# A change to a kernel

A Trainium2 kernel in raw Bass. Each change is traced through the code before it is run; then its result is given, and at the end why.

## The inputs

The reference program's inputs, by name, type and shape:

~~~text
x: float32 [3125, 256]
src: int32 [50000]
dst: int32 [50000]
L0_gnn_W: float32 [256, 256]
L0_gnn_b: float32 [256]
L1_gnn_Wq: float32 [256, 256]
L1_gnn_bq: float32 [256]
L1_gnn_Wk: float32 [256, 256]
L1_gnn_bk: float32 [256]
L1_gnn_Wv: float32 [256, 256]
L1_gnn_bv: float32 [256]
L1_gnn_Wskip: float32 [256, 256]
L1_gnn_bskip: float32 [256]
L1_gnn_Wgate: float32 [1, 768]
L1_gnn_bgate: float32 [1]
L1_gnn_ln_w: float32 [256]
L1_gnn_ln_b: float32 [256]
L1_gnn_prelu_a: float32 []
L2_gnn_weight: float32 [256, 256]
L2_gnn_attn_l: float32 [4, 64]
L2_gnn_attn_r: float32 [4, 64]
L3_gnn_W1: float32 [256, 256]
L3_gnn_b1: float32 [256]
L3_gnn_W2: float32 [256, 256]
L3_gnn_b2: float32 [256]
~~~

## The kernel

This version passes the check below. Parts that the changes do not touch are left out, as marked.

~~~python
from contextlib import ExitStack
import concourse.bass as bass
from concourse import mybir
F32 = mybir.dt.float32
BF16 = mybir.dt.bfloat16
I32 = mybir.dt.int32
ALU = mybir.AluOpType
ACT = mybir.ActivationFunctionType
X_AXIS = mybir.AxisListType.X
P = 128
N = 3125
E = 50000
D = 256
H = 4
HD = D // H
NT = 26
USED = -(-N // P)
TAIL = N - (USED - 1) * P
ROWS = 392
PAD_ROW = ROWS - 1
PAD_DST = 1 << 20
NW = 416
WG = 104
GRP = 8
RING = 2 * GRP
ITER = NW // RING
AW = D + 2 * H
BIG = 1.0e30
EPS = 1e-5
NPAIR = NT // 2
TABLES = 4
SW = D + 1
def gnn_kernel(nc, x, edges, edges_t, w_all, w_l2, bias, attn, wgate, scalars, out):
    ctx = ExitStack()
    with ctx:
        def sb(name, shape, dt=F32):
            return ctx.enter_context(nc.sbuf_tensor(name, shape, dt))
        def sem(name):
            return ctx.enter_context(nc.semaphore(name))
        def table(name, width):
            return nc.dram_tensor(name, [NT * P, width], F32).ap()
        y0_table = table("y0_table", D)
        q_table = table("q_table", D)
        v_table = table("v_table", D)
        l2_table = table("l2_table", AW)
        al_table = table("al_table", H)
        sums = [nc.dram_tensor(f"sums{n}", [NT * P + P, SW], F32).ap() for n in range(TABLES)]
        src_rows = nc.dram_tensor("src_rows", [NW, P], F32).ap()
# ... lines 49 to 58 stand in the diff
        wgate_bc = sb("wgate_bc", [P, 3 * D])
        scal_bc = sb("scal_bc", [P, 2])
        stage = sb("stage", [P, 2, D])
        xT = sb("xT", [P, 2, 2, P])
        ident = sb("ident", [P, P])
        ones = sb("ones", [P, P])
        iota_d = sb("iota_d", [P, P])
# ... lines 66 to 82 left out
        srcT = sb("srcT", [P, NW], I32)
        dstl = sb("dstl", [P, NW + GRP])
        idx_stage = sb("idx_stage", [P, 2, GRP], I32)
        l2_idx = sb("l2_idx", [P, 2, USED], I32)
        deg = sb("deg", [P, NT])
# ... lines 88 to 97 stand in the diff
        rstd = sb("rstd", [P, NT])
        small = sb("small", [P, 4, NT])
        ral = sb("ral", [P, NT, H])
        alpha = sb("alpha", [P, NT, H])
        den4 = sb("den4", [P, NT, H])
# ... lines 103 to 106 left out
        tile_row = sb("tile_row", [P, NW])
        spare_row = sb("spare_row", [P, 1])
        def within(tensor, at, shape, dt=F32):
# ... lines 110 to 116 stand in the diff
            sizes.pop(names[0])
            return flat.rearrange(f"p ({' '.join(names)}) -> p {' '.join(names)}", **sizes) if len(names) > 1 else flat
        NB = NW // 32
        rows_f = within(acc[0], 1024, [WG, 4, 2 * P])
        work_i = within(acc[0], 2048, [WG, 4, 2 * P], I32)
        attn_bc = within(acc[0], 3072, [P, 2, D])
# ... lines 123 to 128 stand in the diff
        iota_b = within(ring, 2 * NW, [P, P // 2]).bitcast(BF16)
# ... lines 130 to 147 stand in the diff
        zeros = within(maskT, 0, [P, SW])
        ps = ctx.enter_context(nc.psum_tensor("ps", [P, 8, 512], F32))
        ps_flat = ps[:].rearrange("p b c -> p (b c)")
# ... lines 151 to 158 left out
        got = [sem(f"got{n}") for n in range(RING)]
        const_ready, x_tail, ones_ready = sem("const_ready"), sem("x_tail"), sem("ones_ready")
# ... lines 161 to 165 left out
        l2_logits, l2_exps = sem("l2_logits"), sem("l2_exps")
        y0_ready, qv_ready, ks_ready = sem("y0_ready"), sem("qv_ready"), sem("ks_ready")
        l2_ready, y3_ready, out_ready = sem("l2_ready"), sem("y3_ready"), sem("out_ready")
# ... lines 169 to 177 stand in the diff
        staged = sem("staged")
        turned = sem("turned")
        xT_ready = sem("xT_ready")
# ... lines 181 to 195 stand in the diff
        chunk_used, tri_ready, srcf_ready = sem("chunk_used"), sem("tri_ready"), sem("srcf_ready")
        XW, QV, K, SKIP, L2P, L3P = range(6)
        NGRP = NW // GRP
        GATHERS = [AGG0, SCORE, ATT]
# ... lines 200 to 265 left out
        def _(pool):
            pool.memset(ones[:], 1.0).then_inc(ones_ready, 1)
            pool.memset(zeros, 0.0).then_inc(zeros_ready, 1)
            pool.iota(iota_d[:], pattern=[[1, P]], base=0, channel_multiplier=0,
                      allow_small_or_imprecise_dtypes=True).then_inc(const_ready, 1)
            pool.iota(iota_b, pattern=[[1, P]], base=0, channel_multiplier=0,
                      allow_small_or_imprecise_dtypes=True).then_inc(const_ready, 1)
            pool.memset(zero_b, 0.0).then_inc(const_ready, 1)
            pool.iota(wcol[:], pattern=[[WG, 4]], base=0, channel_multiplier=1,
                      allow_small_or_imprecise_dtypes=True).then_inc(const_ready, 1)
            pool.wait_ge(ones_ready, 1)
            pool.affine_select(out=ident[:], in_=ones[:], compare_op=ALU.is_equal, fill=0.0, base=0,
                               pattern=[[-1, P]], channel_multiplier=1).then_inc(const_ready, 1)
# ... lines 279 to 284 stand in the diff
                                        in_offset=bass.IndirectOffsetOnAxis(ap=jidx[:, g:g + 1], axis=0),
                                        ).then_inc(rows_got, 16)
            pool.wait_ge(meta_ready, 1)
            def gathers(loop, table_ap, free, per_group, later):
                before = GATHERS.index(loop) * NGRP
                with pool.Fori(0, ITER) as i:
                    for half in range(2):
                        pool.wait_ge(free, i * (2 * per_group) + (half * per_group + later))
                        pool.sem_inc(pool_steps, 1)
                        pool.tensor_copy(idx_stage[:, half, :],
                                         srcT[:, bass.ds(i * RING + half * GRP, GRP)]).then_inc(idx_staged, 1)
                        pool.wait_ge(idx_staged, i * 2 + (before + half + 1))
                        pool.sem_inc(pool_steps, 1)
                        for j in range(GRP):
                            slot = half * GRP + j
                            pool.indirect_dma_start(
                                out=ring[:, slot, 0:D], out_offset=None, in_=table_ap,
                                in_offset=bass.IndirectOffsetOnAxis(ap=idx_stage[:, half, j:j + 1], axis=0),
                            ).then_inc(got[slot], 16)
            pool.wait_ge(y0_stored, 16)
            gathers(AGG0, y0_table, summed[AGG0], GRP, GRP)
# ... lines 306 to 312 stand in the diff
                                        in_offset=bass.IndirectOffsetOnAxis(ap=l2_idx[:, 1, t:t + 1], axis=0),
                                        ).then_inc(l2_got, 16)
                pool.indirect_dma_start(out=ral[:, t, :], out_offset=None, in_=al_table,
                                        in_offset=bass.IndirectOffsetOnAxis(ap=l2_idx[:, 0, t:t + 1], axis=0),
                                        ).then_inc(l2_got, 16)
            pool.wait_ge(y3_ready, 1)
            pool.affine_select(out=before_tri, in_=ones[:], compare_op=ALU.is_gt, fill=0.0, base=0,
                               pattern=[[1, P]], channel_multiplier=-1).then_inc(tri_ready, 1)
            pool.wait_ge(cleared, 16 * TABLES)
            with pool.Fori(0, ITER) as i:
                for half in range(2):
                    pool.wait_ge(idx_ready, i * 2 + (half + 1))
                    pool.sem_inc(pool_steps, 1)
                    for j in range(GRP):
                        slot = half * GRP + j
                        n = j % TABLES
                        pool.wait_ge(row_out, i * RING + (4 + slot + 1))
                        pool.sem_inc(pool_steps, 1)
# ... lines 331 to 344 stand in the diff
                with act.Fori(0, NPAIR) as i:
                    for a in range(2):
                        nc.scalar.copy(stage[:, a, :], feat[:, bass.ds(i * 2 + a, 1), :]
                                       .rearrange("p a b -> p (a b)")).then_inc(staged, 1)
                    for a in range(2):
                        act.wait_ge(turned, i * 2 + (base + a + 1))
# ... lines 351 to 379 stand in the diff
                act.wait_ge(var_ready, n)
                nc.scalar.activation(sd[:], mv[:, :, 1], ACT.Sqrt, bias=eps_col[:, 0:1]).then_inc(rooted, 1)
            act.sem_inc(evacuated, 2)
            act.wait_ge(in_x, 32)
            with act.Fori(0, NPAIR) as i:
                for a in range(2):
                    nc.scalar.copy(stage[:, a, :], feat[:, bass.ds(i * 2 + a, 1), :]
                                   .rearrange("p a b -> p (a b)")).then_inc(staged, 1)
                for a in range(2):
                    act.wait_ge(turned, i * 2 + (a + 1))
                    act.wait_ge(projected, i * 2 + (a + 1))
                    nc.scalar.copy(xT[:, a, :, :].rearrange("p k n -> p (k n)"),
                                   ps[:, a, 0:2 * P]).then_inc(xT_ready, 1)
                for a in range(2):
                    act.wait_ge(projected, i * 2 + (a + 3))
                    nc.scalar.copy(aux[:, bass.ds(i * 2 + a, 1), :].rearrange("p a b -> p (a b)"),
                                   ps[:, 2 + a, 0:D]).then_inc(evacuated, 1)
            act.wait_ge(deg_ready, 1)
            nc.scalar.activation(dsq[:], deg[:], ACT.Sqrt, bias=ones[:, 0:1]).then_inc(deg_rooted, 1)
            act.wait_ge(dinv_ready, 1)
            act.wait_ge(evacuated, 2 + NT)
            for t in range(HALF, NT):
                nc.scalar.mul(aux[:, t, :], aux[:, t, :], dinv[:, t:t + 1]).then_inc(y0_ready, 1)
            blocks_out(0, lambda g: turnedT[:, g, :])
# ... lines 404 to 415 stand in the diff
            root(2)
            root(3)
            turn_nodes(L2P, 2)
            act.wait_ge(l2_logits, 1)
            nc.scalar.activation(alpha[:], ral[:], ACT.Exp).then_inc(l2_exps, 1)
            root(4)
            turn_nodes(L3P, 3)
            act.sem_inc(maskT_ready[SPREAD], 2)
            act.sem_inc(row_out, 4)
            with act.Fori(0, ITER) as i:
                for side in range(2):
                    for half in range(2):
                        act.wait_ge(maskT_full[SPREAD], i * 4 + (side * 2 + half + 1))
                        act.wait_ge(row_full, i * RING + side * GRP)
                        nc.scalar.copy(maskT[:, half * 4:half * 4 + 4, :].rearrange("p a b -> p (a b)"),
                                       ps[:, half, :]).then_inc(maskT_ready[SPREAD], 1)
# ... lines 432 to 443 stand in the diff
                base = proj * NT
                with pe.Fori(0, NPAIR) as i:
                    for a in range(2):
                        pe.wait_ge(staged, i * 2 + (base + a + 1))
                        pe.transpose(ps[:, a, 0:P], stage[:, a, 0:P], ident[:])
                        pe.transpose(ps[:, a, P:2 * P], stage[:, a, P:2 * P], ident[:]).then_inc(turned, 1)
                    for a in range(2):
                        pe.wait_ge(xT_ready, i * 2 + (base + a + 1))
                        pe.wait_ge(evacuated, i * 2 + (base + a + 1))
                        pe.matmul(ps[:, 2 + a, 0:n], xT[:, a, 0, :], w[:, 0, c0:c0 + n], start=True, stop=False)
                        pe.matmul(ps[:, 2 + a, 0:n], xT[:, a, 1, :], w[:, 1, c0:c0 + n],
                                  start=False, stop=True).then_inc(projected, 1)
            def turn_blocks(first, src):
                for g in range(NB):
# ... lines 458 to 464 stand in the diff
                    for half in range(2):
# ... lines 466 to 483 stand in the diff
                for j in range(GRP):
                    tr = pe.transpose(ps[:, j // 4, (j % 4) * P:(j % 4 + 1) * P], mask[:, half, j, :], ident[:])
                    if j % 4 == 3:
                        tr.then_inc(maskT_full[loop], 1)
                pe.wait_ge(maskT_ready[loop], i * 4 + (2 * half + 4))
            pe.matmul(ps[:, 7, 0:NT], zero_b, zero_b[:, 0:NT], start=True, stop=False, skip_group_check=True)
            def count(i, group):
                pe.wait_ge(place_ready, i * 4 + (group + 1))
                for j in range(GRP):
                    mm = pe.matmul(ps[:, 7, 0:NT], at_place[:, group, j, :],
# ... lines 494 to 516 left out
            pe.matmul(ps[:, 6, 0:NT], ones[:], deg[:], start=True, stop=True).then_inc(cum_ready, 1)
            pe.wait_ge(diag_ready, 1)
            for g in range(4):
                mm = pe.matmul(ps[:, 6, g * WG:(g + 1) * WG], ones[0:WG, :], tile_diag[:, g, :],
                               start=True, stop=True)
            mm.then_inc(tiles_full, 1)
            pe.wait_ge(rowsf_ready, 1)
            for g in range(4):
                pe.transpose(ps[:, 4, g * WG:(g + 1) * WG], rows_f[:, g, 0:P], ident[0:WG, 0:WG])
                tr = pe.transpose(ps[:, 5, g * WG:(g + 1) * WG], rows_f[:, g, P:2 * P], ident[0:WG, 0:WG])
            tr.then_inc(rowsT_ready, 1)
# ... lines 528 to 536 stand in the diff
            pe.wait_ge(ks_ready, 1)
            pe.sem_inc(k_ready, 4)
            tile_regs = [pe.alloc_register(f"k_tile{j}") for j in range(GRP)]
            with pe.Fori(0, ITER) as i:
                for half in range(2):
# ... lines 542 to 544 left out
                    for j in range(GRP):
                        if j % 2 == 0:
                            pe.wait_ge(scored, i * 8 + (half * 4 + j // 2 + 1))
                        mm = pe.matmul(ps[:, 2 + j // 2, (j % 2) * D:(j % 2 + 1) * D], maskT[:, j, :],
                                       aux[:, bass.ds(tiles[j], 1), :].rearrange("p a b -> p (a b)"),
                                       start=True, stop=True)
                        if j % 2 == 1:
# ... lines 552 to 582 stand in the diff
            pe.wait_ge(y3_ready, 1)
            with pe.Fori(0, ITER) as i:
                for half in range(2):
                    pe.load(tile_regs, tile_i[0:1, bass.ds(i * RING + half * GRP, GRP)])
                    tiles = [pe.snap(r, min_val=0, max_val=NT - 1) for r in tile_regs]
                    pe.wait_ge(mask_ready[SPREAD], i * 2 + (half + 1))
                    pe.wait_ge(same_ready, i * 2 + (half + 1))
                    pe.wait_ge(maskT_ready[SPREAD], i * 4 + (2 * half + 2))
                    for j in range(GRP):
                        mm = pe.matmul(ps[:, j // 4, (j % 4) * P:(j % 4 + 1) * P], mask[:, half, j, :],
# ... lines 593 to 596 left out
                    for j in range(GRP):
                        mm = pe.matmul(ps[:, 6, j:j + 1], earlier[:, j, :], ones[:, 0:1], start=True, stop=True)
# ... lines 599 to 606 left out
        def _(v):
            chain = [0]
            def link(ins):
                chain[0] += 1
                ins.then_inc(dve_seq, 1)
                v.wait_ge(dve_seq, chain[0])
            def bias(n, count=1):
                return bias_bc[:, n * D:(n + count) * D]
# ... lines 615 to 624 stand in the diff
            link(v.tensor_tensor(in_tile, dst_parts[:, 1, :].unsqueeze(2).to_broadcast([P, NW, NT]),
                                 iota_d[:, 0:NT].unsqueeze(1).to_broadcast([P, NW, NT]), ALU.is_equal))
            v.sem_inc(counted, 4)
            with v.Fori(0, NPAIR) as i:
                for group in range(4):
                    v.wait_ge(counted, i * 4 + (group + 1))
                    for j in range(GRP):
                        ins = v.tensor_scalar(at_place[:, group, j, :], iota_b,
                                              dst_parts[:, 0, bass.ds(i * (4 * GRP) + group * GRP + j, 1)],
                                              None, ALU.is_equal)
                    ins.then_inc(place_ready, 1)
# ... lines 636 to 681 left out
            def evacuate(proj, write):
                base = proj * NT
                with v.Fori(0, NPAIR) as i:
                    for a in range(2):
                        v.wait_ge(projected, i * 2 + (base + a + 3))
                        write(a, lambda t: t[:, bass.ds(i * 2 + a, 1), :].rearrange("p a b -> p (a b)")
                              ).then_inc(evacuated, 1)
                v.wait_ge(evacuated, 2 + base + NT)
# ... lines 690 to 703 left out
            def mask_loop(loop, slot_free, per_group, later, group):
                make_mask(loop, 0, slice(0, GRP))
                with v.Fori(0, ITER) as i:
                    for half in range(2):
                        v.wait_ge(slot_free, i * (2 * per_group) + (half * per_group + later))
                        make_mask(loop, 1 - half, bass.ds(i * RING + (half + 1) * GRP, GRP))
                        if group:
                            group(i, half)
# ... lines 712 to 714 left out
            for k in range(2):
                for side in range(2):
                    link(v.tensor_tensor(prod[:, 0, 0:D], w2_sb[:, k, 0:D], attn_bc[:, 1 - side, :], ALU.mult))
                    link(v.tensor_reduce(w2_sb[:, k, D + side * H:D + (side + 1) * H],
                                         prod[:, 0, 0:D].rearrange("p (h d) -> p h d", d=HD), X_AXIS, ALU.add))
            v.wait_ge(y0_ready, HALF + 1)
            v.wait_ge(rows_stored, 16)
            link(v.tensor_copy(acc[0][:, :, 0:D], aux[:]))
            link(v.tensor_copy(key4,
# ... lines 724 to 732 stand in the diff
                v.load(tile_regs, tile_i[0:1, bass.ds(i * RING + half * GRP, GRP)])
                for j in range(GRP):
                    t = v.snap(tile_regs[j], min_val=0, max_val=NT - 1)
                    n = half * GRP + j
                    v.wait_ge(summed[loop], i * RING + (full + n + 1))
                    v.wait_ge(added[loop], i * RING + (free + n - 1))
                    into = acc[j % 2][:, bass.ds(t, 1), 0:width].rearrange("p a b -> p (a b)")
                    v.tensor_tensor(into, into, ps[:, bank(j), 0:width], ALU.add).then_inc(added[loop], 1)
            def aggregate(loop):
                v.sem_inc(added[loop], 8)
                mask_loop(loop, summed[loop], GRP, 2 * GRP,
                          lambda i, half: add_group(loop, i, half, D, RING, 8, lambda j: j))
                v.wait_ge(added[loop], 8 + NW)
            norms = [0]
            def layernorm(src, dst, tiles=NT):
                norms[0] += 1
                for t in range(tiles):
                    ins = v.bn_stats(stats[:, t, :], src[:, t, :])
# ... lines 751 to 779 left out
            def scores(i, half):
                for q in range(4):
                    slot = half * GRP + 2 * q
# ... lines 783 to 787 left out
                    v.tensor_tensor(prod[:, q % 2, :].rearrange("p (a b) -> p a b", a=2),
                                    ps[:, 2 + q, :].rearrange("p (a b) -> p a b", a=2),
                                    ring[:, slot:slot + 2, 0:D],
                                    ALU.mult).then_inc(prod_ready, 1)
                    v.wait_ge(prod_ready, chain_at)
                    v.tensor_reduce(score[:, bass.ds(i * RING + slot, 2), :].rearrange("p a h -> p (a h)"),
                                    prod[:, q % 2, :].rearrange("p (g d) -> p g d", d=HD), X_AXIS,
                                    ALU.add).then_inc(scored, 1)
            v.sem_inc(scored, 4)
# ... lines 797 to 852 stand in the diff
            link(v.tensor_scalar(den4[:], acc[0][:, :, D:D + H], 1e-30, None, ALU.max))
            link(v.reciprocal(den4[:], den4[:]))
            for h in range(H):
                ins = v.tensor_tensor(a0[:, :, h * HD:(h + 1) * HD], a0[:, :, h * HD:(h + 1) * HD],
                                      per_node(den4[:, :, h], HD), ALU.mult)
# ... lines 858 to 965 left out
    rows = np.zeros((ROWS, 2, P), np.int32)
    rows[:, 1, :] = PAD_DST
    for side, name in enumerate(("src", "dst")):
# ... lines 969 to 976 left out
    bias = np.concatenate([f[n] for n in ("L0_gnn_b", "L1_gnn_bq", "L1_gnn_bv", "L1_gnn_bk", "L1_gnn_bskip",
                                          "L1_gnn_ln_w", "L1_gnn_ln_b", "L3_gnn_b1", "L3_gnn_b2")])
# ... lines 979 to 992 left out
~~~

## The check

Each version is built for the chip and then run in the instruction-level simulator with its race detector on. The run must end, and the outputs must be finite and agree with the reference within bounds. A version can fail by a data race, a semaphore race, a deadlock, NaN or inf, wrong values, a read of memory that it has not written, or a refusal by the build. The simulator fills memory that was never written with NaN and refuses most reads of bytes that still belong to an earlier tile.

## Change 1, to the kernel above

~~~diff
--- before.py
+++ after.py
@@ -49,10 +49,10 @@
         feat = sb("feat", [P, NT, D])
         acc = [sb(f"acc{n}", [P, NT, AW]) for n in range(2)]
         aux = sb("aux", [P, NT, D])
-        ring = sb("ring", [P, RING, SW])
+        ring = sb("ring", [P, RING, D + H])
         mask = sb("mask", [P, 2, GRP, P])
         maskT = sb("maskT", [P, GRP, P])
-        ev = sb("ev", [P, GRP, D + H])
+        pairs = sb("pairs", [P, 2 * GRP * P])
         w_sb = sb("w_sb", [P, 2, 7 * D])
         w2_sb = sb("w2_sb", [P, 2, AW])
         bias_bc = sb("bias_bc", [P, 9 * D])
@@ -88,10 +88,12 @@
         dsq = sb("dsq", [P, NT])
         dinv = sb("dinv", [P, NT])
         rcnt = sb("rcnt", [P, NT])
-        reset = sb("reset", [P, NW // 32, P])
+        starts = sb("starts", [P, NW * P // 32 + 1])
+        joined = sb("joined", [P, NW + 1])
+        one_seg = sb("one_seg", [P, NW])
+        lane = sb("lane", [P, 32])
+        same_head = sb("same_head", [P, P])
         score = sb("score", [P, NW, H])
-        mfull = sb("mfull", [P, NW, H])
-        ex_in = sb("ex_in", [P, GRP, H])
         stats = sb("stats", [P, NT, 6])
         mv = sb("mv", [P, NT, 2])
         sd = sb("sd", [P, NT])
@@ -110,7 +112,8 @@
             words = 1
             for n in shape[1:]:
                 words *= n
-            flat = tensor[:].rearrange("p t f -> p (t f)")[0:shape[0], at:at + words]
+            flat = tensor[:] if len(tensor.shape) == 2 else tensor[:].rearrange("p t f -> p (t f)")
+            flat = flat[0:shape[0], at:at + words]
             flat = flat if dt == F32 else flat.bitcast(dt)
             names = "xyz"[:len(shape) - 1]
             sizes = dict(zip(names, shape[1:]))
@@ -123,6 +126,9 @@
         dst_parts_i = within(acc[0], 3584, [P, 2, NW], I32)
         dst_parts = within(acc[0], 4416, [P, 2, NW])
         tile_diag = within(acc[0], 5248, [WG, 4, WG])
+        lane_of = within(acc[0], 5664, [P, 4], I32)
+        lane_of_f = within(acc[0], 5668, [P, 4])
+        lane_row = within(acc[0], 5672, [P, P])
         in_tile = acc[1][:].rearrange("p t f -> p (t f)")[:, 0:NW * NT // 2].bitcast(BF16).rearrange(
             "p (j c) -> p j c", c=NT)
         edge_cols = within(ring, 0, [P, 2, NW], I32)
@@ -130,18 +136,19 @@
         zero_b = within(ring, 2 * NW + P // 2, [P, P // 2]).bitcast(BF16)
         at_place = mask[:].rearrange("p s g d -> p (s g d)").bitcast(BF16).rearrange(
             "p (s g d) -> p s g d", s=4, g=GRP)
-        sel = within(acc[0], 0, [P, NW, H + 1])
-        treset = within(acc[0], 2080, [P, 2, NW])
-        cand = within(acc[0], 2912, [P, H, NW])
-        mfwd = within(acc[0], 4576, [P, H, NW])
         turnedT = within(acc[1], 0, [P, NB, P])
         runT = within(acc[1], 1664, [P, NB, P])
-        last = within(acc[1], 3328, [P, NB, P])
+        ends = within(acc[1], 3328, [P, 2, NB, 32])
+        carry_w = within(acc[1], 4160, [P, NW - 1])
         key4 = within(acc[1], 4992, [P, NW, H])
+        carry = within(acc[0], 0, [P, 2, NW])
+        carried = within(acc[0], 2 * NW, [P, 2, NW])
+        placed = within(acc[0], 4 * NW, [P, 2, NB, 32])
+        carry_in = within(acc[0], 6 * NW, [P, 2, NB])
         tmp64 = within(acc[0], 0, [P, NT, HD])
-        prod = within(ev, 0, [P, 2, 2 * D])
-        same = within(ev, 0, [P, GRP, P])
-        earlier = within(ev, GRP * P, [P, GRP, P])
+        prod = within(pairs, 0, [P, 2, 2 * D])
+        same = within(pairs, 0, [P, GRP, P])
+        earlier = within(pairs, GRP * P, [P, GRP, P])
         src_row = within(w_sb, 0, [P, 2, GRP, P])
         srcf = within(w_sb, 2 * GRP * P, [P, NW + GRP])
         before_tri = within(w_sb, 2 * GRP * P + NW + GRP, [P, P])
@@ -169,9 +176,9 @@
         dinv_ready = sem("dinv_ready")
         place_ready, counted, deg_full = sem("place_ready"), sem("counted"), sem("deg_full")
         diag_ready, tiles_full = sem("diag_ready"), sem("tiles_full")
-        keys_ready, last_ready, seg_ready, m_ready = (sem("keys_ready"), sem("last_ready"),
-                                                      sem("seg_ready"), sem("m_ready"))
-        sums_out = sem("sums_out")
+        keys_ready, ends_ready, ends_spread = sem("keys_ready"), sem("ends_ready"), sem("ends_spread")
+        starts_ready = sem("starts_ready")
+        less_m, exps_ready, aggregated = sem("less_m"), sem("exps_ready"), sem("aggregated")
         dve_seq = sem("dve_seq")
         pool_steps = sem("pool_steps")
         idx_staged = sem("idx_staged")
@@ -181,15 +188,15 @@
         projected = sem("projected")
         evacuated = sem("evacuated")
         block_turned, block_out = sem("block_turned"), sem("block_out")
-        AGG0, SCORE, SEG, ATT, SPREAD = range(5)
-        mask_ready = [sem(f"mask_ready{n}") for n in range(5)]
-        summed = {n: sem(f"summed{n}") for n in (AGG0, SEG, ATT)}
+        AGG0, SCORE, ATT, SPREAD = range(4)
+        mask_ready = [sem(f"mask_ready{n}") for n in range(4)]
+        summed = {n: sem(f"summed{n}") for n in (AGG0, ATT)}
         added = {n: sem(f"added{n}") for n in (AGG0, ATT)}
-        maskT_full = {n: sem(f"maskT_full{n}") for n in (SCORE, ATT, SPREAD)}
-        maskT_ready = {n: sem(f"maskT_ready{n}") for n in (SCORE, ATT, SPREAD)}
+        maskT_full = {n: sem(f"maskT_full{n}") for n in (SCORE, SPREAD)}
+        maskT_ready = {n: sem(f"maskT_ready{n}") for n in (SCORE, SPREAD)}
         prod_ready = sem("prod_ready")
         k_ready, scored = sem("k_ready"), sem("scored")
-        m_full, less_m, ex_ready, ev_ready = sem("m_full"), sem("less_m"), sem("ex_ready"), sem("ev_ready")
+        ev_ready = sem("ev_ready")
         same_made, idx_steps = sem("same_made"), sem("idx_steps")
         same_ready, dup_full, idx_ready = sem("same_ready"), sem("dup_full"), sem("idx_ready")
         row_full, row_out, group_in = sem("row_full"), sem("row_out"), sem("group_in")
@@ -279,6 +286,9 @@
             pool.memset(eps_col[:], EPS).then_inc(const_ready, 1)
             pool.iota(spare_row[:], pattern=[[0, 1]], base=NT * P, channel_multiplier=1,
                       allow_small_or_imprecise_dtypes=True).then_inc(const_ready, 1)
+            pool.iota(lane_of[:, 0:1], pattern=[[0, 1]], base=0, channel_multiplier=1).then_inc(const_ready, 1)
+            pool.iota(lane_row, pattern=[[0, 32], [1, H]], base=0, channel_multiplier=0,
+                      allow_small_or_imprecise_dtypes=True).then_inc(const_ready, 1)
             pool.wait_ge(jidx_ready, 1)
             for g in range(4):
                 pool.indirect_dma_start(out=work_i[:, g, :], out_offset=None, in_=edges,
@@ -306,7 +316,7 @@
             pool.wait_ge(qv_stored, 32)
             gathers(SCORE, q_table, scored, 4, 0)
             pool.wait_ge(scored, 4 + NW // 2)
-            gathers(ATT, v_table, ev_ready, 4, 0)
+            gathers(ATT, v_table, summed[ATT], GRP, GRP)
             pool.wait_ge(l2_stored, 32)
             for t in range(USED):
                 pool.indirect_dma_start(out=acc[1][:, t, :], out_offset=None, in_=l2_table,
@@ -331,14 +341,14 @@
                         pool.wait_ge(summed_in[n], i * (16 * RING // TABLES) + 16 * (slot // TABLES))
                         pool.sem_inc(pool_steps, 1)
                         pool.indirect_dma_start(
-                            out=sums[n], in_=ring[:, slot, :], in_offset=None,
+                            out=sums[n], in_=ring[:, slot, 0:SW], in_offset=None,
                             out_offset=bass.IndirectOffsetOnAxis(ap=idx_stage[:, half, j:j + 1], axis=0),
                             compute_op=ALU.add).then_inc(summed_in[n], 16)
                         if j == TABLES - 1:
                             pool.sem_inc(group_in, 1)
         @block.scalar
         def _(act):
-            act.wait_ge(const_ready, 7)
+            act.wait_ge(const_ready, 9)
             def turn_nodes(proj, features):
                 base = proj * NT
                 act.wait_ge(feat_ready, features)
@@ -351,29 +361,11 @@
                         act.wait_ge(projected, i * 2 + (base + a + 1))
                         nc.scalar.copy(xT[:, a, :, :].rearrange("p k n -> p (k n)"),
                                        ps[:, a, 0:2 * P]).then_inc(xT_ready, 1)
-            def masks_back(loop):
-                act.sem_inc(maskT_ready[loop], 2)
-                with act.Fori(0, NGRP) as g:
-                    for half in range(2):
-                        act.wait_ge(maskT_full[loop], g * 2 + (half + 1))
-                        if loop == SCORE:
-                            act.wait_ge(k_ready, g * 4 + 4)
-                        else:
-                            act.wait_ge(m_full, g)
-                        nc.scalar.copy(maskT[:, half * 4:half * 4 + 4, :].rearrange("p a b -> p (a b)"),
-                                       ps[:, half, :]).then_inc(maskT_ready[loop], 1)
-                    if loop == ATT:
-                        act.wait_ge(summed[ATT], g * GRP)
-                        act.wait_ge(less_m, g + 1)
-                        nc.scalar.activation(ev[:, :, D:D + H], ex_in[:], ACT.Exp,
-                                             scale=HD ** -0.5).then_inc(ex_ready, 1)
-            def blocks_out(first, dst, heads=H):
+            def blocks_out(first, dst):
                 for g in range(NB):
                     act.wait_ge(block_turned, first + g + 1)
                     src = ps[:, (first + g) % 2, 0:P]
-                    if heads == 1:
-                        src = src.rearrange("p (w h) -> p w h", h=H)[:, :, 0:1]
-                    elif len(dst(g).shape) == 3:
+                    if len(dst(g).shape) == 3:
                         src = src.rearrange("p (w h) -> p w h", h=H)
                     nc.scalar.copy(dst(g), src).then_inc(block_out, 1)
             def root(n):
@@ -404,12 +396,26 @@
             root(1)
             turn_nodes(QV, 1)
             turn_nodes(K, 1)
-            masks_back(SCORE)
+            act.sem_inc(maskT_ready[SCORE], 2)
+            with act.Fori(0, NGRP) as g:
+                for half in range(2):
+                    act.wait_ge(maskT_full[SCORE], g * 2 + (half + 1))
+                    act.wait_ge(k_ready, g * 4 + 4)
+                    nc.scalar.copy(maskT[:, half * 4:half * 4 + 4, :].rearrange("p a b -> p (a b)"),
+                                   ps[:, half, :]).then_inc(maskT_ready[SCORE], 1)
             blocks_out(NB, lambda g: turnedT[:, g, :])
-            blocks_out(2 * NB, lambda g: sel[:, g * 32:g * 32 + 32, H:H + 1], 1)
-            blocks_out(3 * NB, lambda g: sel[:, g * 32:g * 32 + 32, 0:H])
-            turn_nodes(SKIP, 1)
-            masks_back(ATT)
+            act.wait_ge(less_m, 1)
+            nc.scalar.activation(turnedT, turnedT, ACT.Exp, scale=HD ** -0.5).then_inc(exps_ready, 1)
+            blocks_out(2 * NB, lambda g: score[:, g * 32:g * 32 + 32, :])
+            with act.Fori(0, NT) as t:
+                nc.scalar.copy(stage[:, 0, :], feat[:, bass.ds(t, 1), :]
+                               .rearrange("p a b -> p (a b)")).then_inc(staged, 1)
+                act.wait_ge(turned, t + (SKIP * NT + 1))
+                nc.scalar.copy(xT[:, 0, :, :].rearrange("p k n -> p (k n)"),
+                               ps[:, 0, 0:2 * P]).then_inc(xT_ready, 1)
+                act.wait_ge(projected, t + (SKIP * NT + 3))
+                nc.scalar.copy(aux[:, bass.ds(t, 1), :].rearrange("p a b -> p (a b)"),
+                               ps[:, 1, 0:D]).then_inc(evacuated, 1)
             act.wait_ge(logit_ready, 1)
             nc.scalar.activation(small[:, 2, :], small[:, 0, :], ACT.Sigmoid,
                                  bias=scal_bc[:, 1:2]).then_inc(gate_ready, 1)
@@ -432,12 +438,12 @@
                     act.wait_ge(group_in, i * 2 + side)
                     for j in range(GRP):
                         act.wait_ge(row_full, i * RING + (side * GRP + j + 1))
-                        nc.scalar.copy(ring[:, side * GRP + j, :], ps[:, 2 + j % 4, 0:SW]).then_inc(row_out, 1)
+                        nc.scalar.copy(ring[:, side * GRP + j, 0:SW], ps[:, 2 + j % 4, 0:SW]).then_inc(row_out, 1)
             root(5)
             root(6)
         @block.tensor
         def _(pe):
-            pe.wait_ge(const_ready, 7)
+            pe.wait_ge(const_ready, 9)
             pe.wait_ge(ones_ready, 1)
             pe.sem_inc(projected, 2)
             def project(proj, w, c0, n):
@@ -458,7 +464,13 @@
                     if first + g >= 2:
                         pe.wait_ge(block_out, first + g - 1)
                     pe.transpose(ps[:, (first + g) % 2, 0:P], src(g), ident[:]).then_inc(block_turned, 1)
-            def aggregate(loop):
+            def spread_ends(n):
+                pe.wait_ge(ends_ready, n)
+                for side in range(2):
+                    mm = pe.matmul(ps[:, 2 + side, 0:NW], same_head[:],
+                                   ends[:, side, :, :].rearrange("p b n -> p (b n)"), start=True, stop=True)
+                mm.then_inc(ends_spread, 1)
+            def aggregate(loop, banks, width, beside=None):
                 before = GATHERS.index(loop) * ITER * 16
                 pe.sem_inc(summed[loop], RING)
                 with pe.Fori(0, ITER) as i:
@@ -466,18 +478,16 @@
                         pe.wait_ge(mask_ready[loop], i * 2 + (half + 1))
                         for j in range(GRP):
                             slot = half * GRP + j
-                            pe.wait_ge(got[slot], i * 16 + (before + 16))
+                            if loop == ATT:
+                                pe.wait_ge(ev_ready, i * GRP + (half * 4 + j // 2 + 1))
+                            else:
+                                pe.wait_ge(got[slot], i * 16 + (before + 16))
                             pe.wait_ge(added[loop], i * RING + (slot + 1))
-                            pe.matmul(ps[:, j, 0:D], mask[:, half, j, :], ring[:, slot, 0:D],
+                            pe.matmul(ps[:, 8 - banks + j % banks, 0:width], mask[:, half, j, :],
+                                      ring[:, slot, 0:width],
                                       start=True, stop=True).then_inc(summed[loop], 1)
-            def small_sums(loop, dst, rhs):
-                with pe.Fori(0, ITER) as i:
-                    for half in range(2):
-                        pe.wait_ge(mask_ready[loop], i * 2 + (half + 1))
-                        for j in range(GRP):
-                            mm = pe.matmul(dst(i, half * GRP + j), mask[:, half, j, :],
-                                           rhs(i, half * GRP + j), start=True, stop=True)
-                        mm.then_inc(summed[loop], 1)
+                            if beside and j % 2 == 1:
+                                beside(i, half * 4 + j // 2)
             def turn_masks(loop, i, half):
                 pe.wait_ge(mask_ready[loop], i * 2 + (half + 1))
                 pe.wait_ge(maskT_ready[loop], i * 4 + (2 * half + 2))
@@ -528,9 +538,10 @@
             pe.wait_ge(evacuated, 2 + NT)
             pe.wait_ge(keys_ready, 1)
             turn_blocks(0, lambda g: key4[:, g * 32:g * 32 + 32, :].rearrange("p a b -> p (a b)"))
-            pe.wait_ge(block_out, NB)
+            spread_ends(1)
             pe.wait_ge(y0_stored, 16)
-            aggregate(AGG0)
+            pe.wait_ge(starts_ready, 1)
+            aggregate(AGG0, 8, D)
             pe.wait_ge(added[AGG0], 8 + NW)
             project(QV, w_sb, D, 2 * D)
             project(K, w_sb, 3 * D, D)
@@ -552,31 +563,24 @@
                             mm.then_inc(k_ready, 1)
             pe.wait_ge(scored, 4 + NW // 2)
             turn_blocks(NB, lambda g: score[:, g * 32:g * 32 + 32, :].rearrange("p a b -> p (a b)"))
-            pe.wait_ge(last_ready, 1)
-            turn_blocks(2 * NB, lambda g: last[:, g, :])
-            pe.wait_ge(seg_ready, 1)
-            turn_blocks(3 * NB, lambda g: runT[:, g, :])
-            pe.wait_ge(block_out, 4 * NB)
-            small_sums(SEG, lambda i, n: ps_flat[:, bass.ds(i * (RING * 8) + n * 8, 5)],
-                       lambda i, n: sel[:, bass.ds(i * RING + n, 1), 0:5].rearrange("p a b -> p (a b)"))
-            pe.wait_ge(sums_out, 1)
-            project(SKIP, w_sb, 4 * D, D)
-            pe.wait_ge(evacuated, 2 + 4 * NT)
-            pe.wait_ge(m_ready, 1)
-            with pe.Fori(0, ITER) as i:
-                for half in range(2):
-                    turn_masks(ATT, i, half)
-                    pe.wait_ge(less_m, i * 2 + half)
-                    for j in range(GRP):
-                        mm = pe.matmul(ps[:, 2, j * H:(j + 1) * H], maskT[:, j, :],
-                                       mfull[:, bass.ds(i * RING + half * GRP + j, 1), :]
-                                       .rearrange("p a b -> p (a b)"), start=True, stop=True)
-                    mm.then_inc(m_full, 1)
-                    for j in range(GRP):
-                        pe.wait_ge(ev_ready, i * 8 + (4 + half * 4 + j // 2 + 1))
-                        pe.wait_ge(added[ATT], i * RING + (half * GRP + j + 1))
-                        pe.matmul(ps[:, 3 + j % 4, 0:D + H], mask[:, half, j, :], ev[:, j, :],
-                                  start=True, stop=True).then_inc(summed[ATT], 1)
+            spread_ends(2)
+            pe.wait_ge(block_out, 2 * NB)
+            pe.wait_ge(exps_ready, 1)
+            turn_blocks(2 * NB, lambda g: turnedT[:, g, :])
+            def skip(t, step):
+                if step == 0:
+                    pe.wait_ge(staged, t + (SKIP * NT + 1))
+                    pe.wait_ge(xT_ready, t + SKIP * NT)
+                    pe.transpose(ps[:, 0, 0:P], stage[:, 0, 0:P], ident[:])
+                    pe.transpose(ps[:, 0, P:2 * P], stage[:, 0, P:2 * P], ident[:]).then_inc(turned, 1)
+                elif step == 4:
+                    pe.wait_ge(xT_ready, t + (SKIP * NT + 1))
+                    pe.wait_ge(evacuated, t + (SKIP * NT + 2))
+                    pe.matmul(ps[:, 1, 0:D], xT[:, 0, 0, :], w_sb[:, 0, 4 * D:5 * D], start=True, stop=False)
+                    pe.matmul(ps[:, 1, 0:D], xT[:, 0, 1, :], w_sb[:, 1, 4 * D:5 * D], start=False, stop=False)
+                    pe.matmul(ps[:, 1, 0:D], ones[0:1, :], bias_bc[0:1, 4 * D:5 * D], start=False,
+                              stop=True).then_inc(projected, 1)
+            aggregate(ATT, 4, D + H, skip)
             pe.wait_ge(added[ATT], 4 + NW)
             project(L2P, w2_sb, 0, AW)
             project(L3P, w_sb, 5 * D, 2 * D)
@@ -615,10 +619,16 @@
             def over_tiles(row, tiles=NT):
                 return row.unsqueeze(1).to_broadcast([P, tiles, row.shape[-1]])
             v.memset(feat[:, USED - 1:NT, :], 0.0).then_inc(x_tail, 1)
-            v.wait_ge(const_ready, 7)
+            v.wait_ge(const_ready, 9)
             v.wait_ge(in_edges, 16)
             dst_i = edge_cols[:, 1, :]
             v.tensor_copy(l2_idx[:], edge_cols[:, :, 0:USED])
+            v.tensor_single_scalar(lane_of[:, 1:2], lane_of[:, 0:1], H - 1, ALU.bitwise_and)
+            v.tensor_single_scalar(lane_of[:, 2:3], lane_of[:, 0:1], 2, ALU.arith_shift_right)
+            link(v.tensor_copy(lane_of_f[:, 0:1], lane_of[:, 0:1]))
+            link(v.tensor_copy(lane_of_f[:, 1:3], lane_of[:, 1:3]))
+            v.tensor_scalar(same_head[:], lane_row, lane_of_f[:, 1:2], None, ALU.is_equal)
+            link(v.tensor_scalar(lane[:], iota_d[:, 0:32], lane_of_f[:, 2:3], None, ALU.is_equal))
             v.tensor_single_scalar(dst_parts_i[:, 0, :], dst_i, P - 1, ALU.bitwise_and)
             link(v.tensor_single_scalar(dst_parts_i[:, 1, :], dst_i, 7, ALU.arith_shift_right))
             link(v.tensor_copy(dst_parts, dst_parts_i))
@@ -724,9 +734,27 @@
                                dstl[:, 0:NW].unsqueeze(2).to_broadcast([P, NW, H])))
             v.sem_inc(keys_ready, 1)
             v.wait_ge(block_out, NB)
-            link(v.memset(reset[:], -BIG))
-            link(v.tensor_tensor(reset[:, :, 1:P], turnedT[:, :, 0:P - 1], turnedT[:, :, 1:P], ALU.not_equal))
-            link(v.tensor_scalar(reset[:, :, 1:P], reset[:, :, 1:P], -BIG, None, ALU.mult))
+            by_row = starts[:, 0:NB * P].rearrange("p (b e) -> p b e", e=P)
+            link(v.memset(starts[:], -BIG))
+            link(v.tensor_tensor(by_row[:, :, 1:P], turnedT[:, :, 0:P - 1], turnedT[:, :, 1:P], ALU.not_equal))
+            link(v.tensor_scalar(by_row[:, :, 1:P], by_row[:, :, 1:P], -BIG, None, ALU.mult))
+            def spread_ends(rows, n):
+                for side, e in enumerate((0, P - 1)):
+                    ins = v.tensor_tensor(ends[:, side, :, :], lane[:].unsqueeze(1).to_broadcast([P, NB, 32]),
+                                          rows[:, :, e].unsqueeze(2).to_broadcast([P, NB, 32]), ALU.mult)
+                ins.then_inc(ends_ready, 1)
+                v.wait_ge(ends_spread, n)
+            first, last = ps[:, 2, 0:NW], ps[:, 3, 0:NW]
+            spread_ends(turnedT, 1)
+            link(v.memset(joined[:], 1.0))
+            link(v.tensor_copy(one_seg[:], first))
+            link(v.tensor_tensor(joined[:, 1:NW], one_seg[:, 1:NW], last[:, 0:NW - 1], ALU.not_equal))
+            link(v.tensor_tensor(carry_w, tw[:, 1:NW], tw[:, 0:NW - 1], ALU.not_equal))
+            link(v.tensor_tensor(joined[:, 1:NW], joined[:, 1:NW], carry_w, ALU.max))
+            link(v.tensor_scalar(joined[:], joined[:], -BIG, None, ALU.mult))
+            link(v.tensor_tensor(one_seg[:], one_seg[:], last, ALU.not_equal))
+            link(v.tensor_scalar(one_seg[:], one_seg[:], -BIG, None, ALU.mult))
+            v.sem_inc(starts_ready, 1)
             link(v.memset(acc[1][:], 0.0))
             tile_regs = [v.alloc_register(f"add_tile{j}") for j in range(GRP)]
             def add_group(loop, i, half, width, full, free, bank):
@@ -797,56 +825,54 @@
             mask_loop(SCORE, maskT_full[SCORE], 2, 0, scores)
             v.wait_ge(scored, 4 + NW // 2)
             v.wait_ge(qv_stored, 32)
-            link(v.memset(last, 1.0))
-            link(v.tensor_scalar(last[:, :, 0:P - 1], reset[:, :, 1:P], 0.0, None, ALU.is_lt))
-            v.sem_inc(last_ready, 1)
-            link(v.memset(treset, -BIG))
-            link(v.tensor_tensor(treset[:, 0, 1:NW], tw[:, 1:NW], tw[:, 0:NW - 1], ALU.not_equal))
-            link(v.tensor_scalar(treset[:, 0, 1:NW], treset[:, 0, 1:NW], -BIG, None, ALU.mult))
-            link(v.tensor_copy(treset[:, 1, 0:NW - 1], treset[:, 0, 1:NW]))
             v.wait_ge(block_out, 2 * NB)
             flat = lambda t: t.rearrange("p g e -> p (g e)")
-            link(v.tensor_tensor_scan(flat(runT), flat(reset[:]), flat(turnedT), -BIG, ALU.add, ALU.max))
-            link(v.tensor_tensor(runT, runT, last, ALU.mult))
-            v.sem_inc(seg_ready, 1)
-            mask_loop(SEG, summed[SEG], 1, 0, None)
-            v.wait_ge(summed[SEG], NGRP)
-            at_dst = ps_flat[:, 0:NW * 8].rearrange("p (w c) -> p w c", c=8)
-            v.tensor_copy(sel, at_dst[:, :, 0:H + 1]).then_inc(sums_out, 1)
-            v.wait_ge(sums_out, 1)
-            for h in range(H):
-                link(v.tensor_scalar(cand[:, h, :], sel[:, :, H], BIG, -BIG, ALU.mult, ALU.add))
-                link(v.tensor_tensor(cand[:, h, :], cand[:, h, :], sel[:, :, h], ALU.add))
-                link(v.tensor_tensor_scan(mfwd[:, h, :], treset[:, 0, :], cand[:, h, :], -BIG, ALU.add, ALU.max))
-                link(v.tensor_tensor_scan(cand[:, h, ::-1], treset[:, 1, ::-1], mfwd[:, h, ::-1], -BIG,
+            def row_maxima(values):
+                link(v.tensor_tensor_scan(flat(runT), starts[:, 0:NB * P], flat(values), -BIG, ALU.add, ALU.max))
+                link(v.tensor_tensor_scan(flat(runT)[:, ::-1], starts[:, 1:][:, ::-1], flat(runT)[:, ::-1], -BIG,
                                           ALU.add, ALU.max))
-                link(v.tensor_copy(mfull[:, :, h], cand[:, h, :]))
-            evacuate(SKIP, lambda a, at: v.tensor_tensor(at(aux), ps[:, 2 + a, 0:D], bias(4), ALU.add))
-            v.sem_inc(m_ready, 1)
+            row_maxima(turnedT)
+            spread_ends(runT, 2)
+            link(v.tensor_tensor(carry[:, 0, :], joined[:, 0:NW], one_seg[:], ALU.add))
+            link(v.tensor_tensor(carry[:, 1, :], joined[:, 1:], one_seg[:], ALU.add))
+            link(v.tensor_tensor_scan(carried[:, 0, :], carry[:, 0, :], last, -BIG, ALU.add, ALU.max))
+            link(v.tensor_copy(carry[:, 0, :], first))
+            link(v.tensor_tensor_scan(carried[:, 1, ::-1], carry[:, 1, ::-1], carry[:, 0, ::-1], -BIG,
+                                      ALU.add, ALU.max))
+            link(v.memset(carry, -BIG))
+            link(v.tensor_tensor(carry[:, 0, 1:NW], carried[:, 0, 0:NW - 1], joined[:, 1:NW], ALU.add))
+            link(v.tensor_tensor(carry[:, 1, 0:NW - 1], carried[:, 1, 1:NW], joined[:, 1:NW], ALU.add))
+            for side in range(2):
+                ins = v.tensor_tensor(placed[:, side, :, :], lane[:].unsqueeze(1).to_broadcast([P, NB, 32]),
+                                      carry[:, side, :].rearrange("p (b n) -> p b n", n=32), ALU.mult)
+            link(ins)
+            link(v.tensor_reduce(carry_in.rearrange("p s b -> p (s b)"),
+                                 placed.rearrange("p s b n -> p (s b) n"), X_AXIS, ALU.add))
+            for side, e in enumerate((0, P - 1)):
+                ins = v.tensor_tensor(runT[:, :, e], runT[:, :, e], carry_in[:, side, :], ALU.max)
+            link(ins)
+            row_maxima(runT)
+            link(v.tensor_tensor(turnedT, turnedT, runT, ALU.subtract))
+            v.sem_inc(less_m, 1)
+            v.wait_ge(block_out, 3 * NB)
             link(v.memset(acc[0][:], 0.0))
             link(v.memset(acc[1][:], 0.0))
             def attend(i, half):
-                g = lambda k, c: i * (2 * k) + (half * k + c)
-                v.wait_ge(m_full, g(1, 1))
-                v.wait_ge(ex_ready, g(1, 0))
-                v.tensor_tensor(ex_in[:], score[:, bass.ds(i * RING + half * GRP, GRP), :],
-                                ps[:, 2, 0:GRP * H].rearrange("p (w h) -> p w h", h=H),
-                                ALU.subtract).then_inc(less_m, 1)
-                v.wait_ge(ex_ready, g(1, 1))
-                for q in range(4):
-                    slot = half * GRP + 2 * q
-                    for n in range(2):
-                        v.wait_ge(got[slot + n], i * 16 + (2 * ITER * 16 + 16))
-                    for n in range(2):
-                        ins = v.tensor_tensor(ev[:, 2 * q + n, 0:D].rearrange("p (h d) -> p h d", d=HD),
-                                        ring[:, slot + n, 0:D].rearrange("p (h d) -> p h d", d=HD),
-                                        ev[:, 2 * q + n, D:D + H].unsqueeze(2).to_broadcast([P, H, HD]),
-                                        ALU.mult)
-                    ins.then_inc(ev_ready, 1)
-                add_group(ATT, i, half, D + H, 0, 4, lambda j: 3 + j % 4)
+                at = i * RING + half * GRP
+                for n in range(GRP):
+                    v.wait_ge(got[half * GRP + n], i * 16 + (2 * ITER * 16 + 16))
+                    if n == 0:
+                        v.tensor_copy(ring[:, half * GRP:(half + 1) * GRP, D:D + H],
+                                      score[:, bass.ds(at, GRP), :])
+                    if n % 2 == 1:
+                        slot = half * GRP + n - 1
+                        rows = ring[:, slot:slot + 2, 0:D].rearrange("p w (h d) -> p w h d", d=HD)
+                        v.tensor_tensor(rows, rows,
+                                        score[:, bass.ds(i * RING + slot, 2), :].unsqueeze(3)
+                                        .to_broadcast([P, 2, H, HD]), ALU.mult).then_inc(ev_ready, 1)
+                add_group(ATT, i, half, D + H, RING, 4, lambda j: 4 + j % 4)
             v.sem_inc(added[ATT], 4)
-            v.sem_inc(ev_ready, 4)
-            mask_loop(ATT, summed[ATT], GRP, 0, attend)
+            mask_loop(ATT, summed[ATT], GRP, 2 * GRP, attend)
             v.wait_ge(added[ATT], 4 + NW)
             heads = lambda t: t.rearrange("p t (h d) -> p t h d", d=HD)
             link(v.tensor_tensor(acc[0][:, :, 0:D + H], acc[0][:, :, 0:D + H], acc[1][:, :, 0:D + H], ALU.add))
~~~

### Trace

1. Hunks in order.
- Buffers: `ring` rows go from 257 to 260 words and `ev` becomes `pairs`. `reset`, `mfull`, `ex_in` go; `starts`, `joined`, `one_seg`, `lane`, `same_head` arrive.
- `within` accepts 2-D tensors; `lane_of`, `lane_of_f`, `lane_row` sit in `acc[0]`.
- New views `ends`, `carry_w` (`acc[1]`) and `carry`, `carried`, `placed`, `carry_in` (`acc[0]`).
- Semaphores renamed; loop SEG removed.
- Pool: two iotas; ATT gathers gated on `summed[ATT]`; scatter reads `0:SW`.
- ACT: `const_ready` 9; `masks_back` inlined for SCORE; one Exp; a SKIP loop on banks 0 and 1 that writes `aux`; SPREAD writes `0:SW`.
- PE: `spread_ends` (banks 2, 3); `aggregate` with bank count; `skip` inside the ATT loop.
- DVE: lane constants; `starts`, `joined`; row maxima with carries; new `attend`; `evacuate(SKIP, ...)` removed.

2. Space and overlays. `mfull` alone frees 1664 words per partition; the additions (417, 416, 32, 128, 48, 1) come to 1042, so SBUF shrinks. `tile_diag` ends at 5248+416 = 5664, where `lane_of` starts; `lane_row` ends at 5800 of 6864. `ends` covers 3328..4160 and `carry_w` 4160..4575, below `key4` at 4992. `same` and `earlier` fill the 2048 words of `pairs` exactly. Nothing overlaps.

3. Constants. The Pool increments of `const_ready` are `iota_d`, `iota_b`, `zero_b`, `wcol`, `ident`, `eps_col`, `spare_row`, plus two: 9, the value waited for. On DVE the writes of `lane_of[:, 1:2]` and `[:, 2:3]` are followed by a `link` before `lane_of[:, 1:3]` is read. `lane_of[:, 3]` is never read. `same_head` is followed by a linked instruction, and PE reads it only after `ends_ready`.

4. First `spread_ends`. Are banks 2 and 3 free? PE has passed `wait_ge(evacuated, 2 + NT)` = 28, the last ACT copy out of them. The removed `pe.wait_ge(block_out, NB)` is replaced by a chain: DVE waits `block_out` ≥ 13, then increments `ends_ready`, which PE waits for. The output at partition q, column (b, n) is `rows[4n + q%4, b]`, 416 columns, inside one bank. AGG0 overwrites all eight banks only after `starts_ready`, which follows the linked last read of `last`. Each DVE op has at most one PSUM input. The writer of `tw` is in lines left out.

5. Second `spread_ends` and maxima. PE has waited `scored` ≥ 212 = 4 + 26·8, so DVE has left banks 2 to 5. The most negative term is `joined + one_seg` = −2e30, and every scan takes a max with a finite score, so values stay finite. `memset(carry)` fills the edge columns before they are read. ACT's Exp waits `less_m`, and PE re-turns `turnedT` after `exps_ready`. DVE clears `acc[0]` and `acc[1]` after `block_out` ≥ 39, when PE has finished reading `turnedT` and `score` holds the exponentials. This chain is closed at each link.

6. ATT loop, window w = 16i + slot, group G = 2i + half. `summed` starts at 16 and `added` at 4.
- PE waits `added` ≥ w+1. At w = 4 that is 5, add 0 done, and bank 4 is free. At w = 415 it is 416, add 411 done, bank 7.
- DVE adds wait `summed` ≥ 17 + w, which is matmul w, and read bank 4 + j%4, the bank PE writes (8 − 4 + j%4).
- Pool waits `summed` ≥ 8G + 8. G = 0 and 1 pass on the preload, after `scored` ≥ 212. G = 2 needs 24, group 0 consumed.
- `mask_loop` waits 8G + 16, all earlier groups done, before the mask and `ring[..., D:D + H]` are rewritten. The gather writes only `0:D`.
- `ev_ready` rises 4 per group with no preload; PE waits 4G + j//2 + 1, last value 208.
Window 4 needs add 0, which needs only matmul 0 and the eight gathers of the group, so no cycle forms.

7. SKIP counts, base 78. Before the loop `staged` = `turned` = `xT_ready` = 78 and `projected` = `evacuated` = 80. ITER = 26 = NT, so t = i.
- Step 0 waits `staged` ≥ 79 + t and `xT_ready` ≥ 78 + t.
- Step 4 waits `xT_ready` ≥ 79 + t and `evacuated` ≥ 80 + t, the copy of tile t−1 out of bank 1.
- ACT waits `turned` ≥ 79 + t and `projected` ≥ 81 + t.
At t = 0 bank 0 last held block 38 and bank 1 block 37. ACT's copies of them precede, on its FIFO queue, the copies that raise `staged` and `xT_ready`. The totals end at 104, 104, 104, 106, 106, which L2P expects. The pipeline is consistent inside itself.

8. Waits lost with the removed block. `evacuate(SKIP, ...)` wrote `aux` on DVE and ended with `v.wait_ge(evacuated, 2 + base + NT)` = 106. PE also held `wait_ge(evacuated, 2 + 4 * NT)`. Both are gone, and `aux` is now written by ACT: `nc.scalar.copy(aux[:, bass.ds(t, 1), :]..., ps[:, 1, 0:D]).then_inc(evacuated, 1)`. What orders those copies before DVE's use of `aux`? After the loop DVE waits only `added[ATT]` ≥ 420, which follows PE matmul 415. PE's last wait on `evacuated` before that matmul is step 4 at t = 25, value 105, the copy of tile 24. The copy of tile 25 raises `evacuated` to 106. PE first waits for that value in `project(L2P)`, after the ATT loop. No DVE line of the diff waits for it. The Trainium skill, "Trainium Architecture — The Big Picture", states that engines are independent processors ordered only through semaphores. So ACT's write of `aux[:, 25, :]` has no order against what DVE does right after the loop.

9. Does DVE touch tile 25 then? The lines that read the skip rows are left out, and the diff adds nothing there. The printed lines show that ACT goes from the SKIP loop to `wait_ge(logit_ready, 1)` for the gate Sigmoid. Its next increment, `gate_ready`, therefore comes only after the gate logit has been produced. The printed per-node work runs over all 26 tiles: `small` is [P, 4, NT], `over_tiles` and `layernorm` default to NT, and `den4` and `tmp64` span NT. A read of the skip rows over NT tiles includes tile 25, padding or not, and meets the unordered write.

10. Remaining places. The scatter and its ACT copy both use `0:SW` = 257 words of the 260-word row. The bias matmul accumulates after a `start=True` in bank 1 and starts at partition 0. The inlined SCORE loop repeats the old waits.

11. Weighing. Counts, banks, space and values close in steps 2 to 7, so no deadlock, NaN or refusal follows from the printed lines. One fault remains: the wait for `evacuated` ≥ 106 left with the DVE evacuation, and the last ACT write of `aux` is unordered against DVE's use of the skip rows. The gap is in the semaphore graph, so it exists on every schedule. The uncertainty is that the reading line is not printed. The forecast is a data race on `aux[:, 25, :]`.

Verdict before the run: it fails with a data race (chance of passing: 22 in 100).

### Result

The version failed with a data race.

~~~text
RaceCondition: Single-core race (core 0)
READ(aux) without proper synchronization with prior op WRITE(aux) which is Activation instruction #419, but this READ is only synchronized with Activation instructions through #418.
Prior Instruction I-1015 : ACT TensorCopy out=[dt.float32@aux_set:R[Activation_tmp_1016][[6656, 128], [1, 256]]] in=[dt.float32@ps_set+512:[[4096, 128], [1, 256]]]  update:S[evacuated]++1
Current Instruction I-3895 : DVE TensorTensor wait:S[dve_seq]>=92 out=[dt.float32@acc1_set:[[6864, 128], [264, 26], [1, 256]]] in=[dt.float32@aux_set:[[6656, 128], [1, 6656]], dt.float32@wgate_bc_set:[[768, 128], [0, 26], [1, 256]]] op=AluOpType.mult  update:S[dve_seq]++1
~~~

## Trying a fix

Step 8 found this: ACT #419 is the copy into `aux` that raises `evacuated`, and the DVE multiply of all 26 tiles by `wgate_bc` is synchronized only through #418. The repair has to order DVE behind `evacuated` ≥ 2 + 4 * NT = 106, the wait lost with `evacuate(SKIP, ...)`.

~~~diff
--- before.py
+++ after.py
@@ -875,4 +875,5 @@
             mask_loop(ATT, summed[ATT], GRP, 2 * GRP, attend)
             v.wait_ge(added[ATT], 4 + NW)
+            v.wait_ge(evacuated, 2 + 4 * NT)
             heads = lambda t: t.rearrange("p t (h d) -> p t h d", d=HD)
             link(v.tensor_tensor(acc[0][:, :, 0:D + H], acc[0][:, :, 0:D + H], acc[1][:, :, 0:D + H], ALU.add))
~~~

The new wait stands before every use of `aux` after the ATT loop and covers tile 25. ACT reaches 106 without needing anything from DVE after the loop, so no deadlock arises. Later increments of `evacuated` come from projections L2P and L3P; PE reaches L2P only after the `evacuated` increments of SKIP and new features made by DVE, hence after the wait. A second fault behind the first, in the semaphores or the values, is the remaining risk. Chance of passing: 80 in 100.

The patched version passed the check.

The run confirms that `v.wait_ge(evacuated, 2 + 4 * NT)` closes the race and that no second fault shows in the simulator; the patched version was not run on a chip. It cures the fault: DVE waits for the last copy's own increment. The change stays whole, and the copies of `aux` still overlap the ATT loop. "new features made by DVE" rests on left-out lines: no printed line raises `feat_ready`.

## Why change 1 failed

The Trainium skill, "Trainium Architecture — The Big Picture", gives the rule: engines are ordered only through semaphores. Before the change DVE wrote the skip rows itself and waited for the last write at the end of `evacuate(SKIP, ...)`.

On a chip the pair would be equally unordered, but tile 25 is padding (`USED` = 25), and whether it can reach `out` depends on lines left out; not run.

The trace in hindsight. Step 8 decided it and holds. Step 9 inferred the reader from left-out lines; the message settles it.

Step 2's "Nothing overlaps" is false: `carried` (832..1664) and `placed` (1664..2496) share words of `acc[0]` with `rows_f` (1024..2048) and `work_i` (2048..3072), used at other times. Step 4 left the writer of `tw` unseen. The patched version keeps the lines of steps 2 to 7 and 10 unchanged, so they raise no fault in the simulator.

To carry over. When a change moves a buffer's writes to another engine, list the waits that left with the old block, and check that some chain of waits orders each reader behind the last write that it reads, a padding tile included if it is read.
